# A change to a kernel

A Trainium2 kernel in Tile for eight cores. Each change is traced through the code before it is run; then its result is given, and at the end why.

## The inputs

From the reference program:

~~~python
kernel_name = 'mk_audio_tower_d1_tok_audfeat512_r4_6cce78'
~~~

The reference program's inputs, by name, type and shape, before any split over the cores:

~~~text
x: bfloat16 [64, 750, 128]
L0_tok_W: bfloat16 [128, 2048]
L0_tok_b: bfloat16 [128]
L0_attn_gamma: bfloat16 [128]
L0_attn_beta: bfloat16 [128]
L0_attn_wq1: bfloat16 [512, 128]
L0_attn_wqd: bfloat16 [512, 3]
L0_attn_wk1: bfloat16 [512, 128]
L0_attn_wkd: bfloat16 [512, 3]
L0_attn_wv1: bfloat16 [512, 128]
L0_attn_wvd: bfloat16 [512, 3]
L0_attn_wout: bfloat16 [128, 512]
L0_ffn_gate_weight: bfloat16 [16, 128]
L0_ffn_w1: bfloat16 [16, 512, 128]
L0_ffn_w2: bfloat16 [16, 128, 512]
~~~

## The kernel

This version passes the check below.

~~~python
import concourse.bass as bass
from concourse import mybir
ALU = mybir.AluOpType
ACTF = mybir.ActivationFunctionType
AX = mybir.AxisListType
BF = mybir.dt.bfloat16
F32 = mybir.dt.float32
I32 = mybir.dt.int32
U16 = mybir.dt.uint16
U32 = mybir.dt.uint32
H16 = mybir.dt.float16
AXES = ("core_a", "core_b", "hbm")
NB = 8
N = 93
G = 2
GT = 4 * N
TT = 124
NT = 6
E = 16
XW = 832
NEG = -3.0e38
def input_shard_spec():
    return {
        "x": (AXES, None, None),
        "L0_ffn_w1": (AXES, None, None),
        "L0_ffn_w2": (AXES, None, None),
    }
def bc(ap, axis, n):
    a = ap.unsqueeze(axis)
    shape = list(a.shape)
    shape[axis] = n
    return a.to_broadcast(shape)
def kernel(tc, ins, outs):
    nc = tc.nc
    x, out = ins["x"], outs[0]
    with tc.sbuf_pool(name="const", bufs=1) as C, tc.sbuf_pool(name="work", bufs=1) as S, \
            tc.psum_pool(name="ps", bufs=1) as PP:
        serial = [0]
        rot = {"A": [4, 5], "S": [0, 1, 2, 3], "O": [6, 7]}
        turn = {"A": 0, "S": 0, "O": 0}
        def bank(b, shape, dt, name):
            serial[0] += 1
            return PP.tile(shape, dt, offset=2048 * b, tag="%s_%d" % (name, serial[0]), name=name)
        def psX(x):
            def alloc(shape, dt, name):
                b = rot[x][turn[x] % len(rot[x])]
                turn[x] += 1
                return bank(b, shape, dt, name)
            return alloc
        psA, psS, psO = psX("A"), psX("S"), psX("O")
        V, A, GP, PE = nc.vector, nc.scalar, nc.gpsimd, nc.tensor
        A.preload_act_table_set("natural_log_exp_and_others")
        order = tc.manual_schedule(engines={mybir.EngineType.PE, mybir.EngineType.DVE, mybir.EngineType.Activation,
                                          mybir.EngineType.Pool})
        order.__enter__()
        Wn = S.tile([128, 2048], BF, name="Wn", tag="Wn")
        xs = S.tile([128, 8, 1024], BF, name="xs", tag="big")
        def xload(q):
            nc.sync.dma_start(
                out=xs[0:93, 2 * q:2 * q + 2, :],
                in_=x[2 * q:2 * q + 2, 0:744, :].rearrange("b (c r) d -> c b (r d)", r=8))
        wd, wn = {}, {}
        for nm in ("q", "k", "v"):
            wd[nm] = S.tile([128, 4, 3], BF, name="w%sd" % nm)
            wn[nm] = S.tile([128, 4, 128], BF, name="w%sn" % nm)
        def wload(nm):
            nc.sync.dma_start(out=wn[nm][:], in_=ins["L0_attn_w%s1" % nm].rearrange("(t p) d -> p t d", p=128))
        def wdload(nm):
            nc.sync.dma_start(out=wd[nm][:], in_=ins["L0_attn_w%sd" % nm].rearrange("(t p) j -> p t j", p=128))
        xload(0)
        nc.sync.dma_start(out=xs[93:94, :, 0:768], in_=x[:, 744:750, :].rearrange("b (o r) d -> o b (r d)", o=1))
        nc.sync.dma_start(out=Wn[:], in_=ins["L0_tok_W"][:, :])
        xload(1)
        wdload("q")
        wdload("k")
        xload(2)
        vecs = S.tile([128, 3], BF, name="vecs")
        for i, nm in enumerate(("L0_tok_b", "L0_attn_gamma", "L0_attn_beta")):
            nc.sync.dma_start(out=vecs[:, i:i + 1], in_=ins[nm].rearrange("(p o) -> p o", o=1))
        xload(3)
        wload("q")
        wload("k")
        wdload("v")
        wload("v")
        w1n = S.tile([128, 2, 4, 128], BF, name="w1n")
        nc.sync.dma_start(out=w1n[:], in_=ins["L0_ffn_w1"].rearrange("e (p q) d -> p e q d", q=4))
        w2n = S.tile([128, 2, 512], BF, name="w2n")
        nc.sync.dma_start(out=w2n[:], in_=ins["L0_ffn_w2"].rearrange("e d f -> d e f"))
        won = S.tile([128, 512], BF, name="won")
        nc.sync.dma_start(out=won[:], in_=ins["L0_attn_wout"][:, :])
        gn = S.tile([16, 128], BF, name="gn")
        nc.sync.dma_start(out=gn[:], in_=ins["L0_ffn_gate_weight"][:, :])
        warm = C.tile([128, 512], BF, name="warm")
        V.memset(warm[:], 0.0)
        ident = C.tile([128, 128], BF, name="ident")
        GP.memset(ident[:], 1.0)
        GP.affine_select(out=ident[:], in_=ident[:], compare_op=ALU.is_equal, fill=0.0, base=0,
                         pattern=[[-1, 128]], channel_multiplier=1)
        iotaj = C.tile([128, N], F32, name="iotaj")
        GP.iota(iotaj[:], [[1, N]], base=0, channel_multiplier=0, allow_small_or_imprecise_dtypes=True)
        onesd = C.tile([128, 128], BF, name="onesd")
        V.memset(onesd[:], 1.0 / 128.0)
        ones = C.tile([128, 128], BF, name="ones")
        V.memset(ones[:], 1.0)
        onesh = C.tile([128, 64], H16, name="onesh")
        V.memset(onesh[:], 1.0)
        eps2 = C.tile([128, 1], F32, name="eps2")
        V.memset(eps2[:], 1e-10)
        mhalf = C.tile([TT, 3], F32, name="mhalf")
        GP.memset(mhalf[:], -0.5)
        pTr = [S.tile([128, GT], H16, name="pT%d" % i) for i in range(8)]
        for t in pTr:
            V.memset(t[:], 0.0)
        vt = [S.tile([128, 4, 512], H16, name="v%d" % g) for g in range(G)]
        identh = C.tile([128, 128], H16, name="identh")
        V.tensor_copy(identh[:], ident[:])
        identI = C.tile([128, 144], F32, name="identI")
        identf = identI[:, 0:128]
        V.tensor_copy(identf, ident[:])
        alib = C.tile([128, 8, N], H16, name="alib")
        for h in range(8):
            V.tensor_scalar_mul(alib[:, h, :], iotaj[:], float(2.0 ** -(h + 1)))
        er = C.tile([128, 4], F32, name="er")
        V.tensor_reduce(out=er[96:128], in_=identI[96:128, 96:112].rearrange("p (c b) -> p c b", b=4), axis=AX.X, op=ALU.add)
        dr = C.tile([32, 4], F32, name="dr")
        V.tensor_reduce(out=dr[:], in_=identI[0:32, 0:16].rearrange("p (c b) -> p b c", b=4), axis=AX.X, op=ALU.add)
        V.tensor_scalar_add(dr[:], dr[:], identI[0:32, 16:17])
        w1all = S.tile([128, 8, 1024], BF, name="w1all")
        w2all = S.tile([128, 8, 1024], BF, name="w2all")
        h2s = S.tile([TT, NT, 128], BF, name="h2s")
        h2all = S.tile([TT, 8, NT * 128], BF, name="h2all")
        rts = S.tile([48, 3 * TT + 4], BF, name="rts")
        rtall = S.tile([48, 8, 3 * TT + 4], BF, name="rtall")
        ysend = S.tile([16, 128], F32, name="ysend")
        yall = S.tile([128, 128], F32, name="yall")
        WT = S.tile([128, 16, 128], BF, name="WT", tag="WT")
        xT = [S.tile([128, 4, 8, 94], BF, name="xT%d" % g, tag="xT%d" % g) for g in range(G)]
        for g in range(G):
            GP.memset(xT[g][:, :, 6:8, 93:94], 0.0)
        xnT = [S.tile([128, 4, N + 2], H16, name="xnT%d" % g) for g in range(G)]
        h0T = [S.tile([128, 4 + GT], F32, name="h0T%d" % g) for g in range(G)]
        OT = {}
        for g in range(G):
            GP.memset(xnT[g][:, :, 0:2], 0.0)
            GP.memset(h0T[g][:, GT:], 0.0)
            for hh in range(4):
                OT[g, hh] = S.tile([128, 4 + GT], H16, name="OT%d%d" % (g, hh))
        cl = C.tile([128, 8, N], H16, name="cl")
        cr = [C.tile([128, 4, N], H16, name="cr%d" % i) for i in range(2)]
        bm = C.tile([128, 8, N], BF, name="bm")
        delta = C.tile([32, 4, N], H16, name="delta")
        vecf = C.tile([128, 3], F32, name="vecf")
        wdf = S.tile([128, 4, 3], F32, name="wdf")
        def warmup(n):
            ps = psA([128, 512], F32, "ps_warm")
            for _ in range(n):
                PE.matmul(ps[:], lhsT=warm[:, 0:128], rhs=warm[:], start=True, stop=True, skip_group_check=True)
        def perm(t):
            return t[:, 0:GT].rearrange("q (i p) -> q p i", i=3)
        def tokens(ap):
            return ap.rearrange("q (p i) -> q p i", i=3)
        Wv = Wn[:].rearrange("e (d p) -> e d p", p=16)
        cpy = {"V": V.tensor_copy, "A": A.copy}
        def wtrans(half, eng):
            ps = psS([128, 8, 128], BF, "ps_W")
            for p in range(8):
                PE.transpose(ps[:, p, :], Wv[:, :, half * 8 + p], ident[:])
            cpy[eng](WT[:, half * 8:half * 8 + 8, :], ps[:])
        def xtrans(b, eng):
            t = xT[b // 4][:, b % 4]
            ps = psS([128, 8, 94], BF, "ps_x")
            for r in range(8):
                k = 94 if r < 6 else 93
                PE.transpose(ps[:, r, 0:k], xs[0:k, b, r * 128:(r + 1) * 128], ident[0:k, 0:k])
            def evac():
                cpy[eng[0]](t[:, 0:6, :], ps[:, 0:6, :])
                cpy[eng[-1]](t[:, 6:8, 0:93], ps[:, 6:8, 0:93])
            return evac
        toks = {}
        def tok(g):
            toks[g] = psO([128, 4, N], F32, "ps_tok")
            for p in range(16):
                o, r = divmod(p, 8)
                PE.matmul(toks[g][:], lhsT=WT[:, p, :], rhs=xT[g][:, :, r, o:o + N], start=(p == 0), stop=(p == 15))
        lnst = {}
        def ln1a(g, later=False):
            psf = toks[g][:].rearrange("p a b -> p (a b)")
            h0b = S.tile([128, GT], BF, name="h0b", bufs=2)
            V.tensor_scalar_add(h0b[:], psf, vecf[:, 0:1])
            A.activation(perm(h0T[g]), tokens(psf), ACTF.Identity, bias=vecf[:, 0:1])
            def mean():
                pm = (psO if g else psA)([128, GT], F32, "ps_mean")
                PE.matmul(pm[:], lhsT=onesd[:], rhs=h0b[:], start=True, stop=True)
                lnst[g] = pm
            return mean if later else mean()
        def ln1b(g):
            pm = lnst[g]
            xc = S.tile([128, GT], F32, name="xc", bufs=2)
            V.tensor_sub(tokens(xc[:]), perm(h0T[g]), tokens(pm[:]))
            sq = S.tile([128, GT], BF, name="sq", bufs=2)
            A.activation(sq[:], xc[:], ACTF.Square)
            pv = (psO if g else psA)([128, GT], F32, "ps_var")
            PE.matmul(pv[:], lhsT=onesd[:], rhs=sq[:], start=True, stop=True)
            lnst[g] = xc, pv
        def ln1c(g):
            xc, pv = lnst[g]
            lnv = S.tile([128, GT], F32, name="lnv", bufs=2)
            A.activation(lnv[:], pv[:], ACTF.Ln, bias=eps2[:], scale=1.0 + 1e-5)
            A.activation(lnv[:], lnv[:], ACTF.Exp, scale=-0.5)
            lnst[g] = xc, lnv
        def ln1d(g):
            xc, lnv = lnst[g]
            V.tensor_mul(xc[:], xc[:], lnv[:])
            V.tensor_scalar(out=xnT[g][:, :, 2:N + 2], in0=xc[:].rearrange("p (b n) -> p b n", b=4),
                            scalar1=vecf[:, 1:2], scalar2=vecf[:, 2:3], op0=ALU.mult, op1=ALU.add)
        wT = {nm: [S.tile([128, 3, 128], H16, name="w%sT%d" % (nm, t)) for t in range(4)] for nm in ("q", "k")}
        wT["v"] = S.tile([128, 3, 512], H16, name="wvT")
        dgs = {}
        dgall = S.tile([128, 12, 3, 128], BF, name="dg", tag="dg")
        def diag(nm):
            for t in range(4):
                dg = dgall[:, 4 * "qkv".index(nm) + t]
                if nm == "q":
                    for j in range(3):
                        V.tensor_scalar(out=dg[:, j, :], in0=ident[:], scalar1=wdf[:, t, j:j + 1], scalar2=None,
                                        op0=ALU.mult)
                else:
                    GP.tensor_tensor(out=dg, in0=bc(ident[:], 1, 3), in1=bc(wd[nm][:, t, :], 2, 128), op=ALU.mult)
                dgs[nm, t] = dg
        def wprep(nm, t, eng, psP):
            ps = psP([128, 3, 128], F32, "ps_w")
            PE.matmul(ps[:], lhsT=wn[nm][:, t, :], rhs=dgs[nm, t], start=True, stop=True)
            return lambda: cpy[eng](wT[nm][:, :, t * 128:(t + 1) * 128] if nm == "v" else wT[nm][t][:], ps[:])
        qT, kT = {}, {}
        def qk(g, t, engs):
            for nm, dst, eng in (("q", qT, engs[0]), ("k", kT, engs[1])):
                ps = psA([128, 4, N], F32, "ps_qk")
                for j in range(3):
                    PE.matmul(ps[:], lhsT=wT[nm][t][:, j, :], rhs=xnT[g][:, :, j:j + N], start=(j == 0), stop=(j == 2))
                d = S.tile([128, 4, N], H16, name="%sT%d%d" % (nm, g, t))
                cpy[eng](d[:], ps[:])
                dst[g, t] = d
        def vproj(g, b, eng):
            ps = psA([N, 512], F32, "ps_v")
            for j in range(3):
                PE.matmul(ps[:], lhsT=xnT[g][:, b, j:j + N], rhs=wT["v"][:, j, :], start=(j == 0), stop=(j == 2))
            cpy[eng](vt[g][0:N, b, :], ps[:])
        negs = {}
        for g in range(G):
            for hf in range(2):
                negs[g, hf] = S.tile([N, 32], H16, name="negm%d%d" % (g, hf))
                GP.memset(negs[g, hf][:], 0.0)
                GP.memset(negs[g, hf][:, 16:17], 1.0)
        def rowmax(g, hf):
            pss = [psS([N, 512], F32, "ps_s") for _ in range(4)]
            for c in range(4):
                PE.matmul(pss[c][:, 0:GT].rearrange("p (b j) -> p b j", b=4), lhsT=ident[:, 0:N],
                          rhs=bc(bm[:, 4 * hf + c, :], 1, 4), start=True, stop=False, skip_group_check=True)
            for hh in range(2):
                for b in range(4):
                    for par in range(2):
                        pb = 64 * par
                        PE.matmul(pss[2 * hh + par][:, b * N:(b + 1) * N], lhsT=qT[g, 2 * hf + hh][pb:pb + 64, b, :],
                                  rhs=kT[g, 2 * hf + hh][pb:pb + 64, b, :], start=False, stop=(b == 3),
                                  skip_group_check=True)
            for c in range(4):
                V.tensor_reduce(out=negs[g, hf][:, 4 * c:4 * c + 4],
                                in_=pss[c][:, 0:GT].rearrange("p (b j) -> p b j", b=4),
                                axis=AX.X, op=ALU.max, negate=True)
        def rowmaxT(g, hf, psP=None):
            pt = (psP or psA)([32, N], H16, "ps_nm")
            PE.transpose(pt[:], negs[g, hf][:], identh[0:N, 0:N])
            V.tensor_tensor(out=cr[hf][96:128], in0=bc(pt[:], 1, 4), in1=delta[:], op=ALU.mult)
        def scores(g, hf):
            pss = [psS([N, 512], F32, "ps_st") for _ in range(4)]
            for c in range(4):
                PE.matmul(pss[c][:, 0:GT], lhsT=cl[:, 4 * hf + c, :], rhs=cr[hf][:].rearrange("p b j -> p (b j)"),
                          start=True, stop=False, skip_group_check=True)
            for hh in range(2):
                for b in range(4):
                    for par in range(2):
                        pb = 64 * par
                        PE.matmul(pss[2 * hh + par][:, b * N:(b + 1) * N], lhsT=kT[g, 2 * hf + hh][pb:pb + 64, b, :],
                                  rhs=qT[g, 2 * hf + hh][pb:pb + 64, b, :], start=False, stop=(b == 3),
                                  skip_group_check=True)
            for c in range(4):
                A.activation(pTr[4 * hf + c][0:N], pss[c][:, 0:GT], ACTF.Exp)
        def pv(g, hh, psP):
            pu = psP([128, 512], F32, "ps_u")
            po = psP([128, 512], F32, "ps_o")
            for par in range(2):
                pb = 64 * par
                PE.matmul(pu[pb:pb + 64, 0:GT], lhsT=onesh[:, 0:64], rhs=pTr[2 * hh + par][:],
                          start=True, stop=True, skip_group_check=True)
            for b in range(4):
                for par in range(2):
                    pb = 64 * par
                    h = 2 * hh + par
                    PE.matmul(po[pb:pb + 64, b * N:(b + 1) * N], lhsT=vt[g][:, b, h * 64:h * 64 + 64],
                              rhs=pTr[2 * hh + par][:, b * N:(b + 1) * N], start=True, stop=True,
                              skip_group_check=True)
            rec = S.tile([128, GT], F32, name="rec", bufs=3)
            A.activation(rec[:], pu[:, 0:GT], ACTF.Ln)
            A.activation(rec[:], rec[:], ACTF.Exp, scale=-1.0)
            return lambda: V.tensor_mul(perm(OT[g, hh]), tokens(po[:, 0:GT]), tokens(rec[:]))
        iota16 = C.tile([128, E], F32, name="iota16")
        xn2 = {}
        oh = S.tile([TT, 2, NT, E], F32, name="oh")
        M = [S.tile([TT, 3, E + 1], BF, name="M%d" % g) for g in range(G)]
        dl = S.tile([TT, NT], F32, name="dl")
        v8 = S.tile([TT, NT, 8], F32, name="v8")
        i8 = S.tile([TT, NT, 8], U32, name="i8")
        wog = S.tile([128, 4, 144], H16, name="wog")
        wlo = S.tile([128, 4, 16], H16, name="wlo")
        hps, rsts = {}, {}
        def begin(g, b):
            hps[g] = bank(b, [128, 3, 144], F32, "ps_h1")
            for i in range(3):
                PE.matmul(hps[g][:, i, :], lhsT=h0T[g][:, TT * i:TT * i + 128], rhs=identI[:], start=(i == 0), stop=False,
                          skip_group_check=True)
        def accum(g, t):
            for i in range(3):
                w = OT[g, t][:, TT * i:TT * i + 128]
                PE.matmul(hps[g][:, i, :], lhsT=w, rhs=wog[:, t, :], start=False, stop=False, skip_group_check=True)
                PE.matmul(hps[g][:, i, 128:144], lhsT=w, rhs=wlo[:, t, :], start=False, stop=(t == 3), skip_group_check=True)
        def gate(g):
            ks = slice(3 * g, 3 * g + 3)
            for i in range(3):
                V.max(v8[:, 3 * g + i, :], hps[g][0:TT, i, 128:144])
            for i in range(3):
                V.max_index(i8[:, 3 * g + i, :], v8[:, 3 * g + i, :], hps[g][0:TT, i, 128:144])
            V.tensor_tensor(out=oh[:, :, ks, :], in0=bc(bc(iota16[0:TT, :], 1, 3), 1, 2),
                            in1=bc(i8[:, ks, 0:2].rearrange("p k a -> p a k"), 3, E), op=ALU.is_equal)
            V.tensor_tensor(out=M[g][:, :, 1:E + 1], in0=oh[:, 0, ks, :], in1=oh[:, 1, ks, :], op=ALU.add)
        def ln2stats(g):
            st = S.tile([TT, 3, 6], F32, name="st", bufs=2)
            mv = S.tile([TT, 3, 2], F32, name="mv", bufs=2)
            for i in range(3):
                V.bn_stats(st[:, i, :], hps[g][0:TT, i, 0:128])
            return st, mv
        def ln2aggr(g, stmv):
            st, mv = stmv
            for i in range(3):
                V.bn_aggr(mv[:, i, :], st[:, i, :])
            rst = S.tile([TT, 3], F32, name="rst", bufs=2)
            GP.tensor_scalar_add(rst[:], mv[:, :, 1], 1e-5)
            GP.tensor_tensor(out=rst[:], in0=rst[:], in1=mhalf[:], op=ALU.pow)
            rsts[g] = mv, rst
        def ln2(g):
            ks = slice(3 * g, 3 * g + 3)
            mv, rst = rsts[g]
            nmr = S.tile([TT, 3], F32, name="nmr", bufs=2)
            GP.tensor_tensor(out=nmr[:], in0=mv[:, :, 0], in1=rst[:], op=ALU.mult)
            GP.tensor_scalar_mul(nmr[:], nmr[:], -1.0)
            for i in range(3):
                t = S.tile([TT, 128], H16, name="xn2_%d" % (3 * g + i))
                A.activation(t[:], hps[g][0:TT, i, 0:128], ACTF.Identity, bias=nmr[:, i:i + 1], scale=rst[:, i:i + 1])
                xn2[3 * g + i] = t
        def route(g):
            ks = slice(3 * g, 3 * g + 3)
            GP.tensor_tensor(out=dl[:, ks], in0=v8[:, ks, 0], in1=v8[:, ks, 1], op=ALU.subtract)
            GP.tensor_tensor(out=dl[:, ks], in0=dl[:, ks], in1=rsts[g][1][:], op=ALU.mult)
        GP.affine_select(out=bm[:], in_=alib[:], compare_op=ALU.is_ge, fill=NEG, base=0,
                         pattern=[[0, 8], [-1, N]], channel_multiplier=1)
        for t in cr:
            GP.memset(t[:], 0.0)
            GP.affine_select(out=t[:], in_=t[:], compare_op=ALU.is_ge, fill=-60000.0, base=0,
                             pattern=[[0, 4], [1, N]], channel_multiplier=-1)
        diag("k")
        GP.memset(vt[0][:], 0.0)
        diag("v")
        GP.memset(vt[1][:], 0.0)
        xg, win, indB, indS, offs, hot = {}, {}, {}, {}, {}, {}
        CH = ((0, 512), (512, 256))
        why = "a count of experts that end at or before the block, clamped to 0..15; a slot number, 0..744"
        for g in range(G):
            xg[g] = S.tile([128, XW], H16, name="xg%d" % g)
            GP.memset(xg[g][:, 768:XW], 0.0)
        def posmm(g, b):
            pp = bank(b, [128, 68], F32, "ps_pos")
            cum = pp[0:TT, 17:68]
            for k in range(3):
                PE.matmul(pp[:, 0:17], lhsT=ones[0:TT, :], rhs=M[g][:, k, :], start=(k == 0), stop=(k == 2),
                          skip_group_check=True)
            PE.matmul(cum, lhsT=Utri[0:TT, 0:TT], rhs=M[g][:].rearrange("p k e -> p (k e)"), start=False, stop=False,
                      skip_group_check=True)
            for k, q in ((1, 0), (2, 0), (2, 1)):
                PE.matmul(cum[:, 17 * k:17 * k + 17], lhsT=ones[0:TT, 0:TT], rhs=M[g][:, q, :], start=False,
                          stop=(q == 1), skip_group_check=True)
            return pp
        pk = {}
        def pos(g, pp):
            off = S.tile([128, 17], F32, name="off%d" % g)
            V.tensor_tensor_scan(out=off[:], data0=onesf[:], data1=pp[:, 0:17], initial=0.0, op0=ALU.mult, op1=ALU.add)
            offs[g] = off
            ps = S.tile([TT, 3, E], F32, name="pos%d" % g)
            V.tensor_tensor(out=ps[:], in0=pp[0:TT, 17:68].rearrange("p (k e) -> p k e", k=3)[:, :, 1:17],
                            in1=bc(off[0:TT, 0:16], 1, 3), op=ALU.add)
            tmp = S.tile([TT, 2, 3, E], F32, name="tmp%d" % g)
            V.tensor_tensor(out=tmp[:], in0=oh[:, :, 3 * g:3 * g + 3, :], in1=bc(ps[:], 1, 2), op=ALU.mult)
            pk[g] = S.tile([TT, 2, 3], F32, name="pk%d" % g)
            V.tensor_reduce(out=pk[g][:], in_=tmp[:], axis=AX.X, op=ALU.add)
        def blocks(g):
            le = S.tile([1, 11, E], F32, name="le%d" % g)
            V.tensor_tensor(out=le[:], in0=bc(offs[g][0:1, 1:17], 1, 11), in1=bc(blk[0:1, 1:12], 2, E), op=ALU.is_le)
            ebf = S.tile([1, 11], F32, name="ebf%d" % g)
            V.tensor_reduce(out=ebf[:], in_=le[:], axis=AX.X, op=ALU.add)
            eb = S.tile([1, 11], I32, name="eb%d" % g)
            V.tensor_scalar_min(eb[:], ebf[:], 15.0)
            offi = S.tile([1, E], I32, name="offi%d" % g)
            V.tensor_copy(offi[:], offs[g][0:1, 0:16])
            return eb, offi
        def inds(g):
            off, end = offs[g][:, 0:16], offs[g][:, 1:17]
            c1 = S.tile([128, 6, E], F32, name="c1", bufs=2)
            GP.tensor_tensor(out=c1[:], in0=bc(slt[:], 2, E), in1=bc(off, 1, 6), op=ALU.subtract)
            GP.tensor_single_scalar(c1[:], c1[:], 64.0, op=ALU.is_ge)
            c2 = S.tile([128, 6, E], F32, name="c2", bufs=2)
            GP.tensor_tensor(out=c2[:], in0=bc(end, 1, 6), in1=bc(slt[:], 2, E), op=ALU.subtract)
            GP.tensor_single_scalar(c2[:], c2[:], 0.0, op=ALU.is_gt)
            indB[g] = S.tile([128, 6, E], BF, name="indB%d" % g)
            GP.tensor_tensor(out=indB[g][:], in0=c1[:], in1=c2[:], op=ALU.mult)
            c3 = S.tile([128, E], F32, name="c3", bufs=2)
            GP.tensor_tensor(out=c3[:], in0=end, in1=off, op=ALU.subtract)
            GP.tensor_scalar(out=c3[:], in0=c3[:], scalar1=row64[:, 0:1], scalar2=None, op0=ALU.is_gt)
            indS[g] = S.tile([128, 8, E], BF, name="indS%d" % g)
            GP.tensor_tensor(out=indS[g][:], in0=pat[:], in1=bc(c3[:], 1, 8), op=ALU.mult)
        ENG = {"V": mybir.EngineType.DVE, "G": mybir.EngineType.Pool}
        engs = {"V": V, "G": GP}
        def regload(ap, n, top):
            return nc.values_load_multi_w_load_instructions(ap, engines=(ENG[n],), min_val=0, max_val=top,
                                                            skip_runtime_bounds_check_because=why)[1]
        wb = {}
        def weights(g, eb, lo=0, hi=11):
            if not wb:
                wb[0] = wb[1] = S.tile([128, 11, 512], BF, name="wb", tag="dg")
            r = regload(eb[0:1, lo:hi], "G", 15)
            for i in range(lo, hi):
                GP.tensor_copy(wb[g][:, i, :].bitcast(F32), w1f[:, bass.ds(r[i - lo], 1), :].bitcast(F32))
        def windows(g, offi, n, lo, hi):
            r = regload(offi[0:1, lo:hi], n, 744)
            for e in range(lo, hi):
                engs[n].tensor_copy(win[g][:, e, :], xg[g][:, bass.ds(r[e - lo], 64)])
        def onehots(g, c):
            lo, w = CH[c]
            if not hot:
                hot["big"] = S.tile([128, 2, 6, 512], H16, name="onehot", tag="big")
            big = hot["big"][:, (2 * g + c) % 2]
            for k in range(3):
                for a in range(2):
                    V.tensor_scalar(out=big[0:TT, 2 * k + a, 0:w], in0=iotaS[0:TT, lo:lo + w],
                                    scalar1=pk[g][:, a, k:k + 1], scalar2=None, op0=ALU.is_equal)
            hot[g, c] = big
        def gather(g, c, b):
            lo, w = CH[c]
            pg = bank(b, [128, 512], F32, "ps_xg")
            for k in range(3):
                for a in range(2):
                    PE.matmul(pg[:, 0:w], lhsT=xn2[3 * g + k][:], rhs=hot[g, c][0:TT, 2 * k + a, 0:w],
                              start=(k == 0 and a == 0), stop=(k == 2 and a == 1))
            def evac(eng):
                cpy[eng](xg[g][:, lo:lo + w], pg[:, 0:w])
            return evac
        w1f = w1all[:].rearrange("p r (e f) -> p (r e) f", e=2)
        def base(g, P, b):
            ps = bank(b, [128, 2, 512], F32, "ps_h")
            hb = S.tile([128, 2, 512], BF, name="hb", bufs=4)
            for u in range(2):
                for hf in range(2):
                    B = 4 * P + 2 * u + hf
                    PE.matmul(ps[64 * hf:64 * hf + 64, u, :], lhsT=xg[g][:, 64 * B:64 * B + 64],
                              rhs=wb[g][:, max(B - 1, 0), :], start=True, stop=True, skip_group_check=True)
            A.activation(hb[:], ps[:], ACTF.Silu)
            return [(hb[:, u, :], indB[g][:, 2 * P + u, :]) for u in range(2)]
        def starts(g, P, b):
            ps = bank(b, [128, 2, 512], F32, "ps_h")
            hb = S.tile([128, 2, 512], BF, name="hb", bufs=4)
            for u in range(2):
                for hf in range(2):
                    e = 4 * P + 2 * u + hf
                    PE.matmul(ps[64 * hf:64 * hf + 64, u, :], lhsT=win[g][:, e, :], rhs=w1f[:, e, :], start=True, stop=True,
                              skip_group_check=True)
            A.activation(hb[:], ps[:], ACTF.Silu)
            return [(hb[:, u, :], indS[g][:, 2 * P + u, :]) for u in range(2)]
        first = [True]
        def hsum(parts, last=False):
            for u, (hb, ind) in enumerate(parts):
                for q in range(4):
                    PE.matmul(phs[:, q, :], lhsT=hb[:, q * 128:(q + 1) * 128], rhs=ind,
                              start=first[0], stop=(last and u == 1), skip_group_check=True)
                    first[0] = False
        warmup(6)
        e0 = xtrans(0, "V")
        e1 = xtrans(1, "A")
        e0(); e1()
        wtrans(0, "V")
        wtrans(1, "A")
        e2 = xtrans(2, "V")
        e3 = xtrans(3, "VA")
        e2(); e3()
        V.tensor_scalar_mul(wdf[:], wd["q"][:], 0.125)
        V.tensor_copy(vecf[:], vecs[:])
        diag("q")
        tok(0)
        e4 = xtrans(4, "V")
        e5 = xtrans(5, "A")
        ln1a(0)
        e4(); e5()
        e6 = xtrans(6, "V")
        e7 = xtrans(7, "V")
        ln1b(0)
        e6()
        wq = [wprep("q", t, "VA"[t % 2], psO if t < 1 else psS) for t in range(4)]
        e7()
        ln1c(0)
        wq[0](); wq[1]()
        wk = [wprep("k", t, "AV"[t % 2], psS) for t in range(2)]
        ln1d(0)
        wq[2](); wq[3]()
        wk[0](); wk[1]()
        wk = [wprep("k", t, "AV"[t % 2], psS) for t in range(2, 4)]
        tok(1)
        wk[0](); wk[1]()
        wins = S.tile([128, G, E, 64], H16, name="win", tag="WT")
        for g in range(G):
            win[g] = wins[:, g]
        mean = ln1a(1, True)
        qk(0, 0, "VA")
        mean()
        qk(0, 1, "VA")
        ln1b(1)
        V.tensor_copy(delta[:], bc(dr[:], 2, N))
        V.tensor_scalar_mul(cl[0:96], bc(ident[0:96, 0:N], 1, 8), 1024.0)
        ln1c(1)
        ln1d(1)
        rowmax(0, 0)
        wv = [wprep("v", t, "A", psO) for t in range(2)]
        for w in wv:
            w()
        wv = [wprep("v", t, "A", psO) for t in range(2, 4)]
        for w in wv:
            w()
        qk(0, 2, "AA")
        qk(0, 3, "AA")
        rowmaxT(0, 0)
        for a in range(2):
            V.scalar_tensor_tensor(out=cl[96:128, 4 * a:4 * a + 4, :], in0=alib[96:128, 4 * a:4 * a + 4, :],
                                   scalar=identI[96:128, 112:113], in1=bc(er[96:128], 2, N),
                                   op0=ALU.mult, op1=ALU.add)
        pw1 = psO([128, 8, 128], BF, "ps_w1")
        for e in range(2):
            for q in range(4):
                PE.transpose(pw1[:, e * 4 + q, :], w1n[:, e, q, :], ident[:])
        rowmax(0, 1)
        pw2 = psO([128, 8, 128], BF, "ps_w2")
        w2v = w2n[:].rearrange("d e (p q) -> d e p q", q=4)
        for e in range(2):
            for q in range(4):
                PE.transpose(pw2[:, e * 4 + q, :], w2v[:, e, :, q], ident[:])
        w12 = S.tile([128, 2048], BF, name="w12", tag="xT0")
        w1s, w2s = w12[:, 0:1024], w12[:, 1024:2048]
        A.copy(w1s, pw1[:].rearrange("p a b -> p (a b)"))
        vproj(0, 0, "A")
        vproj(0, 1, "A")
        scores(0, 0)
        V.tensor_copy(w2s, pw2[:].rearrange("p a b -> p (a b)"))
        col = tc.collective(replica_groups=[list(range(8))], sems=6,
                            shared_outs=[w1all[:], w2all[:], h2all[:], rtall[:], yall[:]])
        cc = col.__enter__()
        s1, s2, s3, s4, s5, s6 = cc.sems
        n1 = cc.remote_dma_broadcast_einops(w1all[:], w1s, remote_sem=s1, repeat="R p f -> S p R f")
        n2 = cc.remote_dma_broadcast_einops(w2all[:], w2s, remote_sem=s2, repeat="R p f -> S p R f")
        cc.wait_inc(s1, n1, acquire=[w1all[:]])
        cc.wait_inc(s2, n2, acquire=[w2all[:]])
        rowmaxT(0, 1)
        vproj(0, 2, "V")
        vproj(0, 3, "V")
        qk(1, 0, "VA")
        scores(0, 1)
        o = pv(0, 0, psO)
        qk(1, 1, "VV")
        o()
        rowmax(1, 0)
        pwo = psA([128, 4, 128], BF, "ps_wo")
        for t in range(4):
            PE.transpose(pwo[:, t, :], won[:, t * 128:(t + 1) * 128], ident[:])
        gT = S.tile([128, 16], BF, name="gT")
        pgt = psA([128, 16], BF, "ps_g")
        PE.transpose(pgt[:], gn[:], ident[0:16, 0:16])
        V.tensor_copy(wog[:, :, 0:128], pwo[:])
        V.tensor_copy(gT[:], pgt[:])
        wonf = S.tile([128, 512], F32, name="wonf", tag="Wn")
        GP.tensor_copy(wonf[:], won[:])
        o = pv(0, 1, psO)
        qk(1, 2, "AA")
        o()
        qk(1, 3, "AV")
        o = pv(0, 2, psO)
        rowmaxT(1, 0)
        pgm = psA([128, 16], F32, "ps_gm")
        PE.matmul(pgm[:], lhsT=onesd[:], rhs=gT[:], start=True, stop=True)
        V.tensor_tensor(out=identI[:, 128:144], in0=gT[:], in1=pgm[:], op=ALU.subtract)
        rowmax(1, 1)
        o()
        pw = psA([128, 4, 16], F32, "ps_wg")
        for t in range(4):
            PE.matmul(pw[:, t, :], lhsT=wonf[:, t * 128:(t + 1) * 128], rhs=identI[:, 128:144], start=(t == 0), stop=True,
                      skip_group_check=True)
        V.tensor_copy(wog[:, :, 128:144], pw[:])
        V.tensor_tensor(out=wlo[:], in0=pw[:], in1=wog[:, :, 128:144], op=ALU.subtract)
        o = pv(0, 3, psO)
        vproj(1, 0, "A")
        scores(1, 0)
        o()
        rowmaxT(1, 1)
        vproj(1, 1, "V")
        vproj(1, 2, "V")
        scores(1, 1)
        vproj(1, 3, "V")
        for g in range(G):
            GP.memset(M[g][:], 0.0)
            for hh in range(4):
                GP.memset(OT[g, hh][:, GT:], 0.0)
        GP.iota(iota16[:], [[1, E]], base=0, channel_multiplier=0, allow_small_or_imprecise_dtypes=True)
        Utri = C.tile([128, 128], BF, name="Utri")
        GP.affine_select(out=Utri[:], in_=ones[:], compare_op=ALU.is_gt, fill=0.0, base=0,
                         pattern=[[1, 128]], channel_multiplier=-1)
        onesf = C.tile([128, 17], F32, name="onesf")
        GP.memset(onesf[:], 1.0)
        iotaS = C.tile([128, 768], U16, name="iotaS")
        GP.iota(iotaS[:], [[1, 768]], base=0, channel_multiplier=0)
        blk = C.tile([1, 12], F32, name="blk")
        GP.iota(blk[:], [[64, 12]], base=0, channel_multiplier=0, allow_small_or_imprecise_dtypes=True)
        slt = C.tile([128, 6], F32, name="slt")
        GP.iota(slt[:], [[128, 6]], base=0, channel_multiplier=1, allow_small_or_imprecise_dtypes=True)
        row64 = C.tile([128, 1], F32, name="row64")
        pat = C.tile([128, 8, E], F32, name="pat")
        GP.memset(pat[:], 1.0)
        for hf in range(2):
            r = slice(64 * hf, 64 * hf + 64)
            GP.iota(row64[r, :], [[0, 1]], base=0, channel_multiplier=1, allow_small_or_imprecise_dtypes=True)
            GP.affine_select(out=pat[r], in_=pat[r], compare_op=ALU.is_equal, fill=0.0, base=hf,
                             pattern=[[2, 8], [-1, E]], channel_multiplier=0)
        GP.memset(rts[:], 0.0)
        rot["A"] = [5]
        begin(0, 4)
        for t in range(4):
            accum(0, t)
        o = pv(1, 0, psO)
        gate(0)
        o()
        pp = posmm(0, 5)
        o = pv(1, 1, psO)
        sm = ln2stats(0)
        ln2aggr(0, sm)
        pos(0, pp)
        o()
        ln2(0)
        eb0, offi0 = blocks(0)
        weights(0, eb0)
        begin(1, 3)
        accum(1, 0)
        o = pv(1, 2, psO)
        onehots(0, 0)
        A.copy(h2s[:, 0:3, :], hps[0][0:TT, :, 0:128])
        accum(1, 1)
        o()
        ev = gather(0, 0, 5)
        onehots(0, 1)
        o = pv(1, 3, psO)
        ev("A")
        accum(1, 2)
        inds(0)
        ev = gather(0, 1, 2)
        o()
        A.preload_act_table_set("silu_and_others")
        accum(1, 3)
        ev("A")
        gate(1)
        pb = [base(0, 0, 0), base(0, 1, 4)]
        windows(0, offi0, "G", 0, 8)
        pp = posmm(1, 7)
        sm = ln2stats(1)
        ln2aggr(1, sm)
        pos(1, pp)
        phs = bank(6, [128, 4, E], F32, "ps_hs")
        ln2(1)
        windows(0, offi0, "G", 8, 16)
        onehots(1, 0)
        eb1, offi1 = blocks(1)
        weights(1, eb1, 0, 11)
        pb.append(base(0, 2, 0))
        hsum(pb.pop(0))
        pb.append(starts(0, 0, 4))
        hsum(pb.pop(0))
        onehots(1, 1)
        ev = gather(1, 0, 2)
        pb.append(starts(0, 1, 0))
        hsum(pb.pop(0))
        ev("V")
        V.tensor_copy(h2s[:, 3:6, :], hps[1][0:TT, :, 0:128])
        n3 = cc.remote_dma_broadcast_einops(h2all[:], h2s[:].rearrange("p a b -> p (a b)"), remote_sem=s3,
                                            repeat="R p f -> S p R f")
        cc.wait_inc(s3, n3, acquire=[h2all[:]])
        inds(1)
        ev = gather(1, 1, 7)
        pb.append(starts(0, 2, 4))
        hsum(pb.pop(0))
        ev("V")
        windows(1, offi1, "V", 0, 16)
        route(0)
        route(1)
        pb.append(starts(0, 3, 0))
        hsum(pb.pop(0))
        rw = S.tile([TT, 2, NT], F32, name="rw")
        th = S.tile([TT, NT], F32, name="th")
        A.activation(th[:], dl[:], ACTF.Tanh, scale=0.5)
        GP.tensor_scalar(out=rw[:, 0, :], in0=th[:], scalar1=0.5, scalar2=0.5, op0=ALU.mult, op1=ALU.add)
        GP.tensor_scalar(out=rw[:, 1, :], in0=th[:], scalar1=-0.5, scalar2=0.5, op0=ALU.mult, op1=ALU.add)
        R = S.tile([TT, NT, E], BF, name="R")
        r1 = S.tile([TT, 2, NT, E], F32, name="r1")
        GP.tensor_tensor(out=r1[:], in0=oh[:], in1=bc(rw[:], 3, E), op=ALU.mult)
        GP.tensor_tensor(out=R[:], in0=r1[:, 0], in1=r1[:, 1], op=ALU.add)
        sele = C.tile([128, 48], F32, name="sele")
        V.memset(sele[:], 0.0)
        for c in range(2):
            V.tensor_reduce(out=sele[:, 32 * c:32 * c + 16], in_=identf.rearrange("p (r e) -> p e r", r=8),
                            axis=AX.X, op=ALU.add)
        hs = S.tile([128, 4, E], BF, name="hs")
        w2f = w2all[:].rearrange("p r (e q d) -> p (r e) q d", e=2, q=4)
        py = None
        def ypart(P):
            V.tensor_copy(hs[:, :, 4 * P:4 * P + 4], phs[:, :, 4 * P:4 * P + 4])
            for e in range(4 * P, 4 * P + 4):
                for q in range(4):
                    PE.matmul(py[:, e:e + 1], lhsT=w2f[:, e, q, :], rhs=hs[:, q, e:e + 1], start=(q == 0), stop=(q == 3),
                              skip_group_check=True)
        seq = [(base, 0), (base, 1), (base, 2), (starts, 0), (starts, 1), (starts, 2), (starts, 3)]
        for n, (f, P) in enumerate(seq):
            pb.append(f(1, P, (2, 4, 0)[n % 3]))
            hsum(pb.pop(0))
            if n == 0:
                pcnt = bank(7, [48, 1], F32, "ps_cnt")
                for hf in range(2):
                    for g in range(G):
                        for k in range(3):
                            PE.matmul(pcnt[32 * hf:32 * hf + 16], lhsT=M[g][:, k, 1:17], rhs=ones[0:TT, 0:1],
                                      start=(g == 0 and k == 0), stop=(g == 1 and k == 2), skip_group_check=True)
                    V.tensor_copy(rts[32 * hf:32 * hf + 16, 3 * TT:3 * TT + 2].bitcast(F32), pcnt[32 * hf:32 * hf + 16])
            if n == 2:
                pr = bank(7, [48, 3, TT], BF, "ps_rt")
                for k in range(NT):
                    g, i = divmod(k, 3)
                    PE.transpose(pr[32 * g:32 * g + 16, i, :], R[:, k, :], ident[0:TT, 0:TT])
                for g in range(2):
                    V.tensor_copy(rts[32 * g:32 * g + 16, 0:3 * TT], pr[32 * g:32 * g + 16].rearrange("p k t -> p (k t)"))
                n4 = cc.remote_dma_broadcast_einops(rtall[:], rts[:], remote_sem=s4, repeat="R p f -> S p R f")
                cc.wait_inc(s4, n4, acquire=[rtall[:]])
            if n == 5:
                py = bank(7, [128, E], F32, "ps_y")
                ypart(0)
        ypart(1)
        hsum(pb.pop(0))
        ypart(2)
        hsum(pb.pop(0), last=True)
        ypart(3)
        ysb = S.tile([128, E], F32, name="ysb")
        V.tensor_copy(ysb[:], py[:])
        pyt = bank(6, [16, 128], F32, "ps_yt")
        PE.transpose(pyt[:], ysb[:], identf)
        V.tensor_copy(ysend[:], pyt[:])
        n5 = cc.remote_dma_broadcast_einops(yall[:], ysend[:], remote_sem=s5, repeat="R p f -> S (R p) f")
        cc.wait_inc(s5, n5, acquire=[yall[:]])
        col.__exit__(None, None, None)
        cnt = S.tile([48, 1], F32, name="cnt")
        V.memset(cnt[:], 1.0)
        for c in range(2):
            r = slice(32 * c, 32 * c + 16)
            V.tensor_reduce(out=cnt[r], in_=rtall[r, :, 3 * TT:3 * TT + 2].bitcast(F32).rearrange("p r o -> p o r"),
                            axis=AX.X, op=ALU.add)
        V.tensor_scalar_max(cnt[:], cnt[:], 1.0)
        V.reciprocal(cnt[:], cnt[:])
        fbank = [0, 1, 2, 3, 4]
        def prefill(r):
            ps = bank(fbank[r % 5], [TT, 3, 128], F32, "ps_f0")
            PE.matmul(ps[:].rearrange("p a b -> p (a b)"), lhsT=ident[0:TT, 0:TT],
                      rhs=h2all[:, r, 0:384], start=True, stop=False, skip_group_check=True)
            return ps
        pre = {r: prefill(r) for r in range(5)}
        pym = bank(5, [48, 128], F32, "ps_ym")
        PE.matmul(pym[:], lhsT=sele[:], rhs=yall[:], start=True, stop=True)
        ym = S.tile([48, 128], BF, name="ym")
        V.tensor_scalar_mul(ym[:], pym[:], cnt[:, 0:1])
        ov = out.rearrange("(r g b) n d -> r g (b n) d", r=8, g=2)
        osb8 = S.tile([TT, 8, 2, 384], BF, name="osb", tag="big")
        for r in range(8):
            p0 = pre[r]
            p1 = bank((6, 7, 5)[r % 3], [TT, 3, 128], F32, "ps_f1")
            for i in range(3):
                PE.matmul(p0[:, i, :], lhsT=rtall[0:16, r, i * TT:(i + 1) * TT], rhs=ym[0:16, :], start=False,
                          stop=(i == 2), skip_group_check=True)
                PE.matmul(p1[:, i, :], lhsT=rtall[32:48, r, i * TT:(i + 1) * TT], rhs=ym[32:48, :], start=(i == 0),
                          stop=(i == 2), skip_group_check=True)
            osb = osb8[:, r]
            A.copy(osb[:, 0, :], p0[:].rearrange("p a b -> p (a b)"))
            V.tensor_tensor(out=osb[:, 1, :], in0=p1[:].rearrange("p a b -> p (a b)"), in1=h2all[:, r, 384:768],
                            op=ALU.add)
            nc.sync.dma_start(out=ov[r].rearrange("g (p i) d -> p g (i d)", i=3), in_=osb)
            if 1 <= r < 4:
                pre[r + 4] = prefill(r + 4)
        order.__exit__(None, None, None)
~~~

## The check

Each version is built for the chip and then run in the instruction-level simulator with its race detector on. The run must end, and the outputs must be finite and agree with the reference within bounds. A version can fail by a data race, a semaphore race, a deadlock, NaN or inf, wrong values, a read of memory that it has not written, or a refusal by the build. The simulator fills memory that was never written with NaN and refuses most reads of bytes that still belong to an earlier tile. Tile gives a tile its slot at its first write; tiles of one tag take their slots in the order in which the code first writes them, while other ready work may be reordered; a deadlock over slots is found when the kernel is built.

## Change 1, to the kernel above

~~~diff
--- before.py
+++ after.py
@@ -514,13 +514,13 @@
         e7()
         ln1c(0)
         wq[0](); wq[1]()
-        wk = [wprep("k", t, "AV"[t % 2], psS) for t in range(2)]
+        wk = [wprep("k", t, "AV"[t % 2], (psS, psA, psA, psS)[t]) for t in range(3)]
         ln1d(0)
         wq[2](); wq[3]()
-        wk[0](); wk[1]()
-        wk = [wprep("k", t, "AV"[t % 2], psS) for t in range(2, 4)]
+        wk[0](); wk[1](); wk[2]()
+        wk = wprep("k", 3, "V", psS)
         tok(1)
-        wk[0](); wk[1]()
+        wk()
         wins = S.tile([128, G, E, 64], H16, name="win", tag="WT")
         for g in range(G):
             win[g] = wins[:, g]
@@ -529,6 +529,19 @@
         mean()
         qk(0, 1, "VA")
         ln1b(1)
+        pwo = psS([128, 4, 128], BF, "ps_wo")
+        for t in range(4):
+            PE.transpose(pwo[:, t, :], won[:, t * 128:(t + 1) * 128], ident[:])
+        gT = S.tile([128, 16], BF, name="gT")
+        pgt = psS([128, 16], BF, "ps_g")
+        PE.transpose(pgt[:], gn[:], ident[0:16, 0:16])
+        V.tensor_copy(gT[:], pgt[:])
+        pgm = psS([128, 16], F32, "ps_gm")
+        PE.matmul(pgm[:], lhsT=onesd[:], rhs=gT[:], start=True, stop=True)
+        V.tensor_copy(wog[:, :, 0:128], pwo[:])
+        wonf = S.tile([128, 512], F32, name="wonf", tag="Wn")
+        GP.tensor_copy(wonf[:], won[:])
+        V.tensor_tensor(out=identI[:, 128:144], in0=gT[:], in1=pgm[:], op=ALU.subtract)
         V.tensor_copy(delta[:], bc(dr[:], 2, N))
         V.tensor_scalar_mul(cl[0:96], bc(ident[0:96, 0:N], 1, 8), 1024.0)
         ln1c(1)
@@ -541,6 +554,12 @@
         for w in wv:
             w()
         qk(0, 2, "AA")
+        pw = psO([128, 4, 16], F32, "ps_wg")
+        for t in range(4):
+            PE.matmul(pw[:, t, :], lhsT=wonf[:, t * 128:(t + 1) * 128], rhs=identI[:, 128:144], start=(t == 0), stop=True,
+                      skip_group_check=True)
+        V.tensor_copy(wog[:, :, 128:144], pw[:])
+        V.tensor_tensor(out=wlo[:], in0=pw[:], in1=wog[:, :, 128:144], op=ALU.subtract)
         qk(0, 3, "AA")
         rowmaxT(0, 0)
         for a in range(2):
@@ -581,42 +600,27 @@
         qk(1, 1, "VV")
         o()
         rowmax(1, 0)
-        pwo = psA([128, 4, 128], BF, "ps_wo")
-        for t in range(4):
-            PE.transpose(pwo[:, t, :], won[:, t * 128:(t + 1) * 128], ident[:])
-        gT = S.tile([128, 16], BF, name="gT")
-        pgt = psA([128, 16], BF, "ps_g")
-        PE.transpose(pgt[:], gn[:], ident[0:16, 0:16])
-        V.tensor_copy(wog[:, :, 0:128], pwo[:])
-        V.tensor_copy(gT[:], pgt[:])
-        wonf = S.tile([128, 512], F32, name="wonf", tag="Wn")
-        GP.tensor_copy(wonf[:], won[:])
         o = pv(0, 1, psO)
         qk(1, 2, "AA")
         o()
         qk(1, 3, "AV")
         o = pv(0, 2, psO)
         rowmaxT(1, 0)
-        pgm = psA([128, 16], F32, "ps_gm")
-        PE.matmul(pgm[:], lhsT=onesd[:], rhs=gT[:], start=True, stop=True)
-        V.tensor_tensor(out=identI[:, 128:144], in0=gT[:], in1=pgm[:], op=ALU.subtract)
+        o()
         rowmax(1, 1)
-        o()
-        pw = psA([128, 4, 16], F32, "ps_wg")
-        for t in range(4):
-            PE.matmul(pw[:, t, :], lhsT=wonf[:, t * 128:(t + 1) * 128], rhs=identI[:, 128:144], start=(t == 0), stop=True,
-                      skip_group_check=True)
-        V.tensor_copy(wog[:, :, 128:144], pw[:])
-        V.tensor_tensor(out=wlo[:], in0=pw[:], in1=wog[:, :, 128:144], op=ALU.subtract)
         o = pv(0, 3, psO)
         vproj(1, 0, "A")
         scores(1, 0)
         o()
         rowmaxT(1, 1)
         vproj(1, 1, "V")
+        rot["A"] = [5]
+        begin(0, 4)
+        for t in range(4):
+            accum(0, t)
         vproj(1, 2, "V")
         scores(1, 1)
-        vproj(1, 3, "V")
+        vproj(1, 3, "A")
         for g in range(G):
             GP.memset(M[g][:], 0.0)
             for hh in range(4):
@@ -642,30 +646,26 @@
             GP.affine_select(out=pat[r], in_=pat[r], compare_op=ALU.is_equal, fill=0.0, base=hf,
                              pattern=[[2, 8], [-1, E]], channel_multiplier=0)
         GP.memset(rts[:], 0.0)
-        rot["A"] = [5]
-        begin(0, 4)
-        for t in range(4):
-            accum(0, t)
+        gate(0)
         o = pv(1, 0, psO)
-        gate(0)
+        sm = ln2stats(0)
+        ln2aggr(0, sm)
         o()
         pp = posmm(0, 5)
         o = pv(1, 1, psO)
-        sm = ln2stats(0)
-        ln2aggr(0, sm)
+        ln2(0)
         pos(0, pp)
-        o()
-        ln2(0)
         eb0, offi0 = blocks(0)
         weights(0, eb0)
+        o()
+        onehots(0, 0)
         begin(1, 3)
         accum(1, 0)
         o = pv(1, 2, psO)
-        onehots(0, 0)
         A.copy(h2s[:, 0:3, :], hps[0][0:TT, :, 0:128])
         accum(1, 1)
+        ev = gather(0, 0, 5)
         o()
-        ev = gather(0, 0, 5)
         onehots(0, 1)
         o = pv(1, 3, psO)
         ev("A")
@@ -688,8 +688,8 @@
         windows(0, offi0, "G", 8, 16)
         onehots(1, 0)
         eb1, offi1 = blocks(1)
+        pb.append(base(0, 2, 0))
         weights(1, eb1, 0, 11)
-        pb.append(base(0, 2, 0))
         hsum(pb.pop(0))
         pb.append(starts(0, 0, 4))
         hsum(pb.pop(0))
~~~

### Trace

**Step 1. Hunks in order.**
- a: `wprep("k", ...)` now allocates k0 from psS, k1 and k2 from psA, and k3 from psS. Touched: banks 0-3, 4 and 5, and the evacuation order.
- b: the `pwo`, `gT`, `pgt`, `pgm`, `wonf` and `identI[:, 128:144]` work moves to just after `ln1b(1)` and takes psS banks. `wonf` uses tag `Wn`.
- c: `pw`, `wog[:, :, 128:144]` and `wlo` move between `qk(0, 2)` and `qk(0, 3)`, on psO.
- d: the old copies of that work go, and `o()` moves before `rowmax(1, 1)`. `rot["A"] = [5]`, `begin(0, 4)` and four `accum(0, t)` move up between `vproj(1, 1)` and `vproj(1, 2)`. `vproj(1, 3)` evacuates on A.
- e: `gate(0)`, `ln2stats(0)`, `ln2(0)`, `onehots(0, 0)` and `gather(0, 0, 5)` are reordered around the `pv(1, ·)` calls and their closures.
- f: `base(0, 2, 0)` goes before `weights(1, eb1, 0, 11)`.

**Step 2. Hunk a, banks.** The psS turns run x0:0, x1:1, W:2, W:3, x2:0, x3:1, x4:2, x5:3, x6:0, x7:1, q1:2, q2:3, q3:0, k0:1. Bank 1 for k0 holds x7, whose closure `e7()` is issued before k0. The psA turns run warmup:4, mean(0):5, var(0):4, k1:5, k2:4. Does k2 wait on something not yet queued? Bank 4 holds var(0), read by the Ln in `ln1c(0)`, which is already queued on A. Bank 5 holds mean(0), read in `ln1b(0)`. k3 takes psS bank 2, released by `wq[1]()`. The k3 engine is "V", the same as `"AV"[3 % 2]`. No cycle arises.

**Step 3. Hunk b, banks and sources.** `pwo` takes 3, `pgt` 0 and `pgm` 1. Their predecessors q2, q3 and k0 are evacuated by `wq[2](); wq[3]()` and `wk[0]()`. `rowmax(0, 0)` then takes 2, 3, 0, 1, and its matmuls wait for V's copies of `pwo`, `gT` and `pgm`, all queued earlier.
Does `wonf` in tag `Wn` overwrite live data? The last readers of `Wn` are the transposes in `wtrans(1, "A")`, long before. Sources `won` and `gn` come from DMAs issued at the top. `wog` and `wlo` are allocated before this point.
The write `identI[:, 128:144]` is disjoint from the read `identI[96:128, 112:113]`. In the subtract, V has one PSUM input, `pgm`, the other being `gT` in SBUF, which the Trainium skill's PSUM page allows.

**Step 4. Hunk c, psO.** The turns run tok(0):6, q0:7, tok(1):6, mean(1):7, var(1):6, v0..v3: 7, 6, 7, 6, pw:7, pw1:6, pw2:7. Bank 7 for `pw2` waits on V's `wog` and `wlo` operations, which V meets before anything that depends on `pw2`. `wonf` and `identI[:, 128:144]` are written in hunk b, ahead of this read. The `start=(t == 0)` pattern with disjoint columns overwrites where bits are clear. This hunk holds.

**Step 5. Hunk d, the early `accum(0, t)`.** Who writes every byte these matmuls read? The code is `w = OT[g, t][:, TT * i:TT * i + 128]` with TT = 124.
- i = 0 reads columns 0..127.
- i = 1 reads 124..251.
- i = 2 reads 248..375.

`OT` is `[128, 4 + GT]` with GT = 4·93 = 372, so it has columns 0..375. The writer is `V.tensor_mul(perm(OT[g, hh]), ...)`, and `perm` is `t[:, 0:GT]`, columns 0..371. Columns 372..375 need another writer.

**Step 6. The tail's writer.** The setup loop does `GP.memset(xnT[g][:, :, 0:2], 0.0)` and `GP.memset(h0T[g][:, GT:], 0.0)`, but for OT only `OT[g, hh] = S.tile(...)`. The only write of the OT tail is `GP.memset(OT[g, hh][:, GT:], 0.0)`, in the loop that begins `GP.memset(M[g][:], 0.0)`.
That loop is context in the diff and stays after `vproj(1, 3, "A")`. The new order is `vproj(1, 1)`, `begin(0, 4)`, `accum(0, 0..3)`, `vproj(1, 2)`, `scores(1, 1)`, `vproj(1, 3)`, then the memset. In the earlier order the accumulations came after it.

Could the memset still run first? Dependencies are taken in traced order, so the later memset is a write after the read and waits for the matmul. The read therefore precedes the write on every schedule. The tiles have their own names (`OT00` and so on) and thus their own tags, so no earlier tile filled those bytes.

**Step 7. Extent of the damage.** With i = 2, lhsT columns 124..127 are unwritten for t = 0..3, in both the `wog` and the `wlo` matmul. They produce output partitions 124..127 of `hps[0][:, 2, :]`. The later readers take `hps[g][0:TT, ...]`, which is 0..123, so the NaN stays in unread PSUM rows and need not reach an output. The matmul's operand read is itself the fault. `h0T` in `begin` is clean because its tail is set early.

**Step 8. The rest of hunk d.** Bank 4 for `hps[0]` waits for psA users already evacuated in the queue. `vproj(1, 2)` and `vproj(1, 3)` share bank 5, and the second waits for V's copy of the first. `vproj(1, 3)` on A follows the exps of `scores(1, 1)`, whose matmuls are earlier on PE. The four OT tiles of group 0 are written by closures issued before, the last being the `o()` after `scores(1, 0)`.

**Step 9. Hunk e.** `gate(0)` follows the memset of M and the iota for `iota16`. `ln2(0)` on A waits for `rst` on Pool, which is queued earlier. `gather(0, 0, 5)` takes bank 5, whose `pp` is consumed by `pos(0, pp)` before it. `pv(1, 2)` reuses psO banks after the `o()` of `pv(1, 1)`, and that closure is issued first. Nothing blocks here.

**Step 10. Hunk f.** `wb[0] = wb[1]` is one tile. `base(0, 2, 0)` reads slots 7..10, now before Pool overwrites them with group 1's experts. Pool waits for those matmuls, and they wait only for A's Silu on bank 0. This order gives group 0 its own weights, so no fault is added.

**Step 11. Weighing.** Banks, tags and the moved gate preparation hold. One fault is certain on every schedule: `accum(0, t)` at i = 2 reads `OT[0, t][:, 372:376]` ahead of its only writer. The run is expected to stop or be flagged at that first read of unwritten SBUF. NaN on the way, in rows 124..127 of bank 4, is the nearest alternative name for the same event.

Verdict before the run: it reads memory that it has not written, or goes out of bounds (chance of passing: 6 in 100).

### Result

The version read memory that it had not written, or went out of bounds.

~~~text
concourse.bass_interp.WorkerFailure: Worker process crashed during simulation: 1 (exit code 1), 2 (exit code 1), 3 (exit code 1), 4 (exit code 1), 5 (exit code 1), 6 (exit code 1), 7 (exit code 1), 8 (exit code 1)
Worker 1 raised RuntimeError: Attempt to read data for sbuf tensor OT00_210 (id: 57) accessed memory that's partially uninitialized
(The other workers' errors are in this exception's `raised`, and on stderr.)
~~~

## Trying a fix

Steps 5 and 6 found this fault. The message names `OT00_210`, the tile `OT[0, 0]`, which the first early `accum(0, t)` reads up to column 375 at i = 2. A repair must write the tails of all eight `OT` tiles before any `accum`; the setup loop that allocates them, beside the `h0T` tail memset, does that once for both groups.

~~~diff
--- before.py
+++ after.py
@@ -146,4 +146,5 @@
             for hh in range(4):
                 OT[g, hh] = S.tile([128, 4 + GT], H16, name="OT%d%d" % (g, hh))
+                GP.memset(OT[g, hh][:, GT:], 0.0)
         cl = C.tile([128, 8, N], H16, name="cl")
         cr = [C.tile([128, 4, N], H16, name="cr%d" % i) for i in range(2)]
@@ -624,6 +625,4 @@
         for g in range(G):
             GP.memset(M[g][:], 0.0)
-            for hh in range(4):
-                GP.memset(OT[g, hh][:, GT:], 0.0)
         GP.iota(iota16[:], [[1, E]], base=0, channel_multiplier=0, allow_small_or_imprecise_dtypes=True)
         Utri = C.tile([128, 128], BF, name="Utri")
~~~

Pool now writes columns 372..375 of each `OT` tile at setup, and the closures write 0..371, so every column is filled before `accum(0, t)`. The tiles have their own tags and bytes, so an earlier first write displaces nothing and adds no space. Eight small memsets move earlier on Pool and wait for nothing. The remaining risk is a second fault in the reordered banks or in `weights`, hidden so far by the early stop. Chance of passing: 85 in 100.

The patched version passed the check.

The run confirms that each `OT` tail is written before its first read, and the check found no second fault; the patched version was not run on a chip. The repair need not put all eight tails ahead of any `accum`: each tail must be written before the first `accum` that reads it. In change 1 the tails of group 1 already stood ahead of `accum(1, 0)`, so only the four of group 0 were late. The patch cures the fault and adds no needless order. It keeps all of change 1, whose hunks were not tested singly. The tail loop could instead move whole to any place after the `OT` and `M` tiles are allocated and ahead of `begin(0, 4)`.

## Why change 1 failed

The rule comes from the check: a matmul may not read unwritten memory. A later memset does not help, because it is a write after the read and waits for the matmul. Before the change, the tail loop stood ahead of `begin(0, 4)`, and that alone protected these columns.

On a chip, the stale columns are stationary columns 124..127. They feed only output partitions 124..127 of `hps[0]`, while every printed reader takes `hps[g][0:TT, ...]`. By the code, then, only the checker objects (not run on a chip).

The trace in hindsight. The forecast was right. Steps 5 and 6 decided it, and step 7 rightly confines the stale columns to partitions 124..127. Step 2 holds on recount: the psA turns give warmup 4, mean 5, var 4, k1 5, k2 4.

The result settles that the checker refuses the read itself, rather than reporting NaN later. The conclusions of steps 2 to 4 and 8 to 10 on banks and slots are supported by the patched version, which keeps those lines and passed. Step 10 says too much with "they wait only for A's Silu on bank 0": the matmuls of `base(0, 2, 0)` also need group 0's own copies into `wb`, earlier on Pool, and the evacuated columns of `xg[0]`, earlier on A. Its conclusion stands, but the pass does not prove that group 0 gets its own weights. The kernel before change 1 also passed, although there `weights(1, eb1, 0, 11)` rewrote the shared tile ahead of `base(0, 2, 0)`.

To carry over. When a matmul is moved earlier and its slice runs past the columns its main producer writes, find the writer of the padding columns and check that it still stands before the first read.
